# A change to a kernel

A Trainium2 kernel in raw Bass. Each change is traced through the code before it is run; then its result is given, and at the end why.

## The inputs

From the reference program:

~~~python
kernel_name = 'mk_conv_seq_d1_conv_nchw16_5d5294'
~~~

The reference program's inputs, by name, type and shape:

~~~text
x: float32 [16, 16, 197, 768]
L0_conv_down_w: float32 [192, 768]
L0_conv_down_b: float32 [192]
L0_conv_ldw_w: float32 [192, 1, 3, 3]
L0_conv_lpw_w: float32 [192, 192]
L0_conv_lnorm_g: float32 [192]
L0_conv_lnorm_b: float32 [192]
L0_conv_tdw_w: float32 [192, 1, 3]
L0_conv_tpw_w: float32 [192, 192]
L0_conv_tmlp_w1: float32 [384, 192]
L0_conv_tmlp_b1: float32 [384]
L0_conv_tmlp_w2: float32 [192, 384]
L0_conv_tmlp_b2: float32 [192]
L0_conv_tnorm_g: float32 [192]
L0_conv_tnorm_b: float32 [192]
L0_conv_attn_in_w: float32 [576, 192]
L0_conv_attn_in_b: float32 [576]
L0_conv_attn_out_w: float32 [192, 192]
L0_conv_attn_out_b: float32 [192]
L0_conv_aproj_w: float32 [192, 192]
L0_conv_aproj_b: float32 [192]
L0_conv_anorm_g: float32 [192]
L0_conv_anorm_b: float32 [192]
L0_conv_gate_w1: float32 [192, 384]
L0_conv_gate_b1: float32 [192]
L0_conv_gate_w2: float32 [576, 192]
L0_conv_gate_b2: float32 [576]
L0_conv_up_w: float32 [768, 192]
L0_conv_up_b: float32 [768]
L0_conv_cls_w: float32 [768, 192]
L0_conv_cls_b: float32 [768]
~~~

## The kernel

This version passes the check below. Parts that the changes do not touch are left out, as marked.

~~~python
from contextlib import ExitStack
import concourse.bass as bass
from concourse import mybir
F32 = mybir.dt.float32
U32 = mybir.dt.uint32
ACT = mybir.ActivationFunctionType
ALU = mybir.AluOpType
AX = mybir.AxisListType
B, T, SIDE, C, A = 16, 16, 14, 768, 192
HW = SIDE * SIDE
PT = 2 * HW
HA = A // 2
KC = C // 128
PAIRS = T // 2
NPAIR = B * PAIRS
HID = 2 * A
KH = HID // 128
TOPK, HEADS = 8, 4
DH = A // HEADS
NANC = T * TOPK
EPS = 1e-5
PITCH = SIDE + 1
FP = PITCH * PITCH
GUARD = PITCH + 1
ROWS = 2 * SIDE + 1
SPAN = ROWS * PITCH
# ... lines 27 to 40 left out
NSETUP = 2 * A + 2 * HID
CHAIN = {
# ... lines 43 to 49 left out
def after(engine, clip, step):
    steps = CHAIN[engine]
    return clip * len(steps) + (steps.index(step) + 1)
def build(nc, xp, xcls, wdown, w96, wsetup, wcls, w2, aout, v96, v48, v128, consts, out, outcls):
    ds = bass.ds
    with ExitStack() as ctx:
        def sb(name, shape, dt=F32):
            return ctx.enter_context(nc.sbuf_tensor(name, shape, dt))
        def sem(name):
            return ctx.enter_context(nc.semaphore(name))
        WD = sb("WD", [128, KC, A])
        W = sb("W", [HA, NW96])
        W1P = sb("W1P", [HA, 2, HID])
        W2 = sb("W2", [128, KH, A])
        AOUT = sb("AOUT", [DH, HEADS, A])
        VA = sb("VA", [HA, NV96])
        VH = sb("VH", [DH, 3, HEADS])
        VP = sb("VP", [128, KH + 2 * KC])
        CST = sb("CST", [128, 2, 128])
        ONES = sb("ONES", [HA, 128])
        EPSC = sb("EPSC", [HA, 1])
        WARM = sb("WARM", [HA, 1])
        WM = sb("WM", [128, 8])
# ... lines 73 to 78 left out
        LPW, UP, AIN = wt("lpw", A), wt("up", C), wt("attn_in", 3 * A)
        APR, GW1, GW2 = wt("aproj", A), wt("gate1", A), wt("gate2", 3 * A)
        LDW = vec("ldw").rearrange("p (h k) -> p h k", k=9)
        TDW = vec("tdw").rearrange("p (h k) -> p h k", k=3)
        IDENT, MASK = CST[:, 0, :], CST[:, 1, :]
        XA = sb("XA", [128, KC, PT])
        XC = sb("XC", [128, KC, PT])
        PH = sb("PH", [HA, 2, GUARD + 4 * FP + 2])
        DL = sb("DL", [HA, 2, T + 2, HW])
        NRM = sb("NRM", [HA, 4, PAIRS, PT])
        CV = sb("CV", [HA, 2, 2 * FP])
        TV = sb("TV", [HA, 2, PT])
        GL = sb("GL", [HA, 2, PT])
        H1 = sb("H1", [128, KH, PT])
        AD = sb("AD", [HA, 2, PT])
        PD = sb("PD", [HA, 2, 2, PT])
        ADS = sb("ADS", [HA, PT])
        SQ = sb("SQ", [HA, 2, PT])
        SQS = sb("SQS", [HA, 2, PT])
        RY = sb("RY", [HA, 2, PT])
        RT = sb("RT", [HA, 2, PT])
        FT = sb("FT", [HA, 2, PT])
        FU = sb("FU", [HA, 2, 2, PT])
        FS = sb("FS", [HA, 2, B * T])
        MX = sb("MX", [1, 2, TOPK])
        IDN = sb("IDN", [1, 2 * TOPK], U32)
        IDX = sb("IDX", [1, 2 * PAIRS, 2 * TOPK], U32)
        DPS = sb("DPS", [HA, 2, 2, PAIRS])
        G = sb("G", [HA, 2, 2, NANC])
        TOK = sb("TOK", [HA, 2, NANC])
        QH = sb("QH", [DH, HEADS, NANC])
        KHD = sb("KHD", [DH, HEADS, NANC])
        VV = sb("VV", [NANC, A])
        S = sb("S", [NANC, HEADS, NANC])
        ST = sb("ST", [NANC, HEADS, NANC])
        SM = sb("SM", [NANC, 3, HEADS])
        OH = sb("OH", [DH, HEADS, NANC])
        A1 = sb("A1", [HA, 2, NANC])
        A2 = sb("A2", [HA, 2, NANC])
        XCN = sb("XCN", [HA, 2, NANC])
        ASQ = sb("ASQ", [HA, 2, NANC])
        AY = sb("AY", [HA, NANC])
        AT = sb("AT", [HA, NANC])
        Z = sb("Z", [HA, 2, NANC])
        GIN = sb("GIN", [HA, 4])
        GH = sb("GH", [HA, 2])
        GT = sb("GT", [HA, 6])
        GM = sb("GM", [HA, 2])
        GG = sb("GG", [HA, 6])
        GB = sb("GB", [HA, 6])
        GC = sb("GC", [HA, 2])
        PS = ctx.enter_context(nc.psum_tensor("PS", [128, 8, 512], F32))
# ... lines 131 to 141 left out
        delta_ready = sem("delta_ready")
# ... lines 143 to 153 left out
        local_out = sem("local_out")
# ... lines 155 to 158 left out
        w2_done = sem("w2_done")
        trans_out = sem("trans_out")
# ... lines 161 to 170 left out
        scattered = sem("scattered")
# ... lines 172 to 176 left out
        chain_dve = sem("chain_dve")
# ... lines 178 to 183 left out
        WEIGHT_LOADS = 10
# ... lines 185 to 187 left out
        HK = KC // 2
        def halves(bank, n=PT, p=HA):
# ... lines 190 to 202 left out
        def _(sp):
# ... lines 204 to 221 left out
            AHEAD = PAIRS + 2
# ... lines 223 to 244 left out
        def _(pe):
            setup = XC[0:HA].rearrange("p k n -> p (k n)")
            TPW = setup[:, 0:2 * A].rearrange("p (h c) -> p h c", h=2)
# ... lines 248 to 264 left out
            def down_start(s):
                pe.wait_ge(h_ready, KH * s)
            def down_blocks(s, blocks):
                for k in blocks:
                    if k % HK == 0:
                        pe.wait_ge(xa_loaded[k // HK], 16 * s + 16)
                    for m in range(2):
                        mm = nc.tensor.matmul(PS[0:HA, m, 0:PT], WD[:, k, HA * m:HA * m + HA], XA[:, k, :],
                                              start=(k == 0), stop=(k == KC - 1))
                    if k % HK == HK - 1:
                        mm.then_inc(xa_used, 1)
            def down(s):
                down_start(s)
                down_blocks(s, range(KC))
            def local(s):
                pe.wait_ge(conv_gelu, 2 * s + 2)
                pe.wait_ge(trans_out, 2 * s + 1)
                for m in range(2):
                    for h in range(2):
                        mm = nc.tensor.matmul(PS[0:HA, 2 + m, 0:PT], LPW[:, h, HA * m:HA * m + HA], GL[:, h, :],
                                              start=(h == 0), stop=(h == 1))
                mm.then_inc(lpw_done, 1)
            def salience(s):
                pe.wait_ge(abs_summed, s + 1)
                pe.wait_ge(newton_a, s)
                nc.tensor.matmul(PS[0:1, 7, 0:PT], ONES[:, 0:1], ADS[:], start=True, stop=True).then_inc(sal_ready, 1)
            def hidden(s, blocks=range(KH), with_a=True):
                if blocks[0] == 0:
                    pe.wait_ge(tconv_gelu, s + 1)
                    if with_a:
                        pe.wait_ge(ph_ready, 2 * s + 4)
                    pe.wait_ge(newton_a, s + 1)
                for m in blocks:
                    for h in range(2):
                        mm = nc.tensor.matmul(PS[:, (0, 1, 6)[m], 0:PT], W1P[:, h, 128 * m:128 * m + 128], TV[:, h, :],
                                              start=(h == 0), stop=(h == 1))
                    mm.then_inc(w1_done, 1)
            def transition(s):
                pe.wait_ge(local_out, s + 1)
                for k in range(KH):
                    pe.wait_ge(h_ready, KH * s + (KH + k + 1))
                    for m in range(2):
                        mm = nc.tensor.matmul(PS[0:HA, 2 + m, 0:PT], W2[:, k, HA * m:HA * m + HA], H1[:, k, :],
                                              start=(k == 0), stop=(k == KH - 1))
                mm.then_inc(w2_done, 1)
            def stats(s, with_a=True):
                for n in range(2):
                    pe.wait_ge(sq_summed, 2 * s + (n + 2))
                    if n and with_a:
                        pe.wait_ge(topk_step, 5 * s + 10)
                    mm = nc.tensor.matmul(PS[0:HA, 6 + n, 0:PT], ONES[:, 0:HA], SQS[:, n, :], start=True, stop=True)
                mm.then_inc(stats_done, 1)
            def up_block(k, m):
                pe.wait_ge(resid, KC * k + (m + 1))
                for h in range(2):
                    mm = nc.tensor.matmul(PS[:, 4 + m % 2, 0:PT], UP[:, h, 128 * m:128 * m + 128],
                                          FU[:, k & 1, h, :], start=(h == 0), stop=(h == 1))
                mm.then_inc(up_done, 1)
            def up(k):
                pe.wait_ge(scattered, k + 2)
                for m in range(KC):
                    up_block(k, m)
            def up_after_chain(k, c):
                pe.wait_ge(scattered, k + 2)
                for m, step in ((0, "gate2"), (1, "newton1")):
                    pe.wait_ge(chain_dve, after("dve", c, step))
                    up_block(k, m)
                for m in range(2, KC):
                    up_block(k, m)
            def heads(c):
                if not isinstance(c, int) or c:
                    pe.wait_ge(resid, KC * PAIRS * c - (KC - 2))
                pe.wait_ge(chain_dve, after("dve", c, "tok"))
                for part in range(2):
                    for hd in range(HEADS):
                        col = part * A + hd * DH
                        for h in range(2):
                            mm = nc.tensor.matmul(PS[0:DH, 4 + part, hd * NANC:(hd + 1) * NANC], AIN[:, h, col:col + DH],
                                                  TOK[:, h, :], start=(h == 0), stop=(h == 1))
                mm.then_inc(chain_pe, 1)
            def values(c):
                pe.wait_ge(chain_dve, after("dve", c, "q"))
                for h in range(2):
                    mm = nc.tensor.matmul(PS[:, 4, 0:A], TOK[:, h, :], AIN[:, h, 2 * A:3 * A], start=(h == 0), stop=(h == 1))
                mm.then_inc(chain_pe, 1)
            def scores(c):
                pe.wait_ge(chain_dve, after("dve", c, "k"))
                for hd in range(HEADS):
                    mm = nc.tensor.matmul(PS[:, 5, hd * NANC:(hd + 1) * NANC], QH[:, hd, :], KHD[:, hd, :], start=True, stop=True)
                mm.then_inc(chain_pe, 1)
            def turn(c):
                pe.wait_ge(chain_act, after("act", c, "v"))
                pe.wait_ge(chain_dve, after("dve", c, "prob"))
                for hd in range(HEADS):
                    mm = nc.tensor.transpose(PS[:, 4, hd * NANC:(hd + 1) * NANC], S[:, hd, :], IDENT)
                mm.then_inc(chain_pe, 1)
            def mix(c):
                pe.wait_ge(chain_dve, after("dve", c, "turned"))
                for hd in range(HEADS):
                    mm = nc.tensor.matmul(PS[0:DH, 5, hd * NANC:(hd + 1) * NANC], VV[:, hd * DH:(hd + 1) * DH], ST[:, hd, :],
                                          start=True, stop=True)
                mm.then_inc(chain_pe, 1)
            def attn_out(c):
                pe.wait_ge(chain_dve, after("dve", c, "mixed"))
                for m in range(2):
                    for hd in range(HEADS):
                        mm = nc.tensor.matmul(PS[0:HA, 4, m * NANC:(m + 1) * NANC], AOUT[:, hd, HA * m:HA * m + HA],
                                              OH[:, hd, :], start=(hd == 0), stop=(hd == HEADS - 1))
                mm.then_inc(chain_pe, 1)
            def anchors(c):
                pe.wait_ge(chain_dve, after("dve", c, "out"))
                for m in range(2):
                    for h in range(2):
                        mm = nc.tensor.matmul(PS[0:HA, 5, m * NANC:(m + 1) * NANC], APR[:, h, HA * m:HA * m + HA],
                                              A1[:, h, :], start=(h == 0), stop=(h == 1))
                mm.then_inc(chain_pe, 1)
            def mean_gate1(c):
                pe.wait_ge(chain_dve, after("dve", c, "ap_scaled"))
                for h in range(2):
                    nc.tensor.matmul(PS[0:HA, 4, 0:NANC], ONES[:, 0:HA], A2[:, h, :], start=(h == 0), stop=(h == 1))
                for m in range(2):
                    for q in range(4):
                        mm = nc.tensor.matmul(PS[0:HA, 4, 256 + m:257 + m], GW1[:, q, HA * m:HA * m + HA],
                                              GIN[:, q:q + 1], start=(q == 0), stop=(q == 3))
                mm.then_inc(chain_pe, 1)
            def anchor_var(c):
                pe.wait_ge(chain_act, after("act", c, "square"))
                for h in range(2):
                    mm = nc.tensor.matmul(PS[0:HA, 5, 0:NANC], ONES[:, 0:HA], ASQ[:, h, :], start=(h == 0), stop=(h == 1))
                mm.then_inc(chain_pe, 1)
            def gate2(c):
                pe.wait_ge(chain_act, after("act", c, "gelu"))
                for q in range(6):
                    for h in range(2):
                        mm = nc.tensor.matmul(PS[0:HA, 4, 300 + q:301 + q], GW2[:, h, HA * q:HA * q + HA], GH[:, h:h + 1],
                                              start=(h == 0), stop=(h == 1))
                mm.then_inc(chain_pe, 1)
            def upper_half(s):
                local(s - 1)
                hidden(s - 1, (0,))
                salience(s)
                hidden(s - 1, (1, 2))
                transition(s - 1)
            def first_pair(b):
                s, c = b * PAIRS, b - 1
                down_start(s)
                down_blocks(s, (0, 1, 2))
                heads(c)
                down_blocks(s, (3,))
                values(c)
                scores(c)
                down_blocks(s, (4, 5))
                turn(c)
                stats(s - 2)
                mix(c)
                local(s - 1)
                attn_out(c)
                hidden(s - 1, (0,))
                anchors(c)
                salience(s)
                hidden(s - 1, (1, 2))
                mean_gate1(c)
                transition(s - 1)
                anchor_var(c)
                gate2(c)
            def other_pairs(b):
                with pe.Fori(1, PAIRS) as j:
                    s = b * PAIRS + j
                    k = s - (PAIRS + 1)
                    down_start(s)
                    down_blocks(s, (0, 1))
                    pe.wait_ge(scattered, k + 2)
                    for m in range(4):
                        up_block(k, m)
                        if m == 1:
                            stats(s - 2)
                        if m < 3:
                            down_blocks(s, (m + 2,))
                    down_blocks(s, (5,))
                    up_block(k, 4)
                    up_block(k, 5)
                    upper_half(s)
            down(0)
            salience(0)
# ... lines 449 to 451 left out
                down(j)
                stats(j - 2)
                upper_half(j)
            first_pair(1)
            with pe.Fori(2, B) as b:
                other_pairs(b - 1)
                first_pair(b)
                up_after_chain((b - 1) * PAIRS - 1, b - 1)
            other_pairs(B - 1)
            s, c = NPAIR, B - 1
            heads(c)
            values(c)
            scores(c)
            stats(s - 2, False)
            turn(c)
            local(s - 1)
            mix(c)
            hidden(s - 1, (0, 1, 2), False)
            attn_out(c)
            transition(s - 1)
            anchors(c)
            mean_gate1(c)
            stats(s - 1, False)
            anchor_var(c)
            gate2(c)
            up_after_chain(s - PAIRS - 1, c)
            with pe.Fori(NPAIR - PAIRS, NPAIR) as k:
                up(k)
            pe.wait_ge(cls_loaded, 32)
            pe.wait_ge(cls_mean, 1)
            WC = XC[0:HA].rearrange("p k n -> p (k n)")[:, 0:2 * C].rearrange("p (h n) -> p h n", h=2)
            for m in range(KC):
                pe.wait_ge(resid, KC * NPAIR + 2)
                if m >= 2:
                    pe.wait_ge(cls_out, m - 1)
# ... lines 487 to 491 left out
        def _(act):
# ... lines 493 to 498 left out
            def take_ph(s, j):
                act.wait_ge(xa_used, 2 * s + 4)
                hold(act, delta_ready, 2 * s)
                for h in range(2):
                    nc.scalar.activation(window(PH, h, ph_base(j & 1)),
                                         PS[0:HA, h, 0:PT].rearrange("p (f r c) -> p f r c", f=2, c=SIDE),
                                         ACT.Identity, bias=vec("down_b")[:, h:h + 1]).then_inc(ph_ready, 1)
            def take_abs(s, b, j):
                act.wait_ge(delta_ready, 2 * s + 2)
                hold(act, abs_summed, s)
                for h in range(2):
                    nc.scalar.activation(AD[:, h, :], DL[:, h, ds(2 * j + 1, 2), :].rearrange("p f n -> p (f n)"), ACT.Abs,
                                         accum_out=DPS[:, h, b & 1, ds(j, 1)]).then_inc(abs_ready, 1)
            def take_local(s, j):
                act.wait_ge(lpw_done, s + 1)
                hold(act, fused, s + 1)
                nc.scalar.activation(NRM[:, 0:2, j, :], halves(2), ACT.Identity).then_inc(local_out, 1)
                act.wait_ge(local_out, s + 1)
                hold(act, sq_summed, 2 * s + 1)
                nc.scalar.activation(SQ[:], NRM[:, 0:2, j, :], ACT.Square).then_inc(sq_ready, 1)
            def tconv_gelu_of(s):
                act.wait_ge(tconv_taps, 6 * s + 6)
                nc.scalar.activation(TV[:], TV[:], ACT.Gelu).then_inc(tconv_gelu, 1)
            def hidden_gelus(s):
                act.wait_ge(w2_done, s + 1)
                for m in range(KH):
                    act.wait_ge(w1_done, KH * s + (m + 2))
                    nc.scalar.activation(H1[:, m, :], PS[:, (0, 1, 6)[m], 0:PT], ACT.Gelu,
                                         bias=VP[:, m:m + 1]).then_inc(h_ready, 1)
            def take_transition(s, j):
                hold(act, w2_done, s + 2)
                for h in range(2):
                    nc.scalar.activation(NRM[:, 2 + h, j, :], PS[0:HA, 2 + h, 0:PT], ACT.Identity,
                                         bias=vec("mlp_b2")[:, h:h + 1]).then_inc(trans_out, 1)
                act.wait_ge(trans_out, 2 * s + 3)
                hold(act, sq_summed, 2 * s + 2)
                nc.scalar.activation(SQ[:], NRM[:, 2:4, j, :], ACT.Square).then_inc(sq_ready, 1)
            def conv_gelus(s):
                act.wait_ge(conv_taps, 18 * s + 18)
                act.wait_ge(lpw_done, s)
                for h in range(2):
                    nc.scalar.activation(GL[:, h, :].rearrange("p (f r c) -> p f r c", f=2, c=SIDE),
                                         window(CV, h, 0), ACT.Gelu).then_inc(conv_gelu, 1)
            def gelu_table():
                nc.scalar.activation(WARM[:], EPSC[:], ACT.Gelu)
            def rsqrts(s):
                act.wait_ge(stats_done, s + 2)
                act.wait_ge(normed, s + 1)
                act.wait_ge(normed_trans, s + 1)
                nc.scalar.activation(RY[:], halves(6), ACT.Abs_reciprocal_sqrt, bias=EPSC[:]).then_inc(rs_first, 1)
                act.wait_ge(rs_first, s + 1)
                nc.scalar.activation(RT[:], RY[:], ACT.Square).then_inc(rs_square, 1)
# ... lines 551 to 555 left out
            def take_values(c):
                act.wait_ge(chain_pe, after("pe", c, "v"))
                nc.scalar.activation(VV[:], PS[:, 4, 0:A], ACT.Identity).then_inc(chain_act, 1)
            def attn_exp(c):
                act.wait_ge(chain_dve, after("dve", c, "shifted"))
                nc.scalar.activation(S[:], S[:], ACT.Exp).then_inc(chain_act, 1)
            def anchor_squares(c):
                act.wait_ge(chain_dve, after("dve", c, "centred"))
                nc.scalar.activation(ASQ[:], XCN[:], ACT.Square).then_inc(chain_act, 1)
            def gate_gelu(c):
                act.wait_ge(chain_dve, after("dve", c, "gate1"))
                nc.scalar.activation(GH[:], GH[:], ACT.Gelu).then_inc(chain_act, 1)
            def gate_exp(c):
                act.wait_ge(chain_dve, after("dve", c, "gshift"))
                nc.scalar.activation(GT[:], GT[:], ACT.Exp).then_inc(chain_act, 1)
            def anchor_rsqrt(c):
                act.wait_ge(chain_pe, after("pe", c, "var"))
                nc.scalar.activation(AY[:], PS[0:HA, 5, 0:NANC], ACT.Abs_reciprocal_sqrt, bias=EPSC[:]).then_inc(chain_act, 1)
                act.wait_ge(chain_act, after("act", c, "rsqrt"))
                nc.scalar.activation(AT[:], AY[:], ACT.Square).then_inc(chain_act, 1)
            def first_pair(b):
                s, c = b * PAIRS, b - 1
                take_values(c)
                attn_exp(c)
                take_ph(s, 0)
                rsqrts(s - 2)
                conv_gelus(s - 1)
                take_abs(s, b, 0)
                tconv_gelu_of(s - 1)
                take_local(s - 1, PAIRS - 1)
                hidden_gelus(s - 1)
                anchor_squares(c)
                gate_gelu(c)
                take_transition(s - 1, PAIRS - 1)
                gate_exp(c)
                anchor_rsqrt(c)
                act.wait_ge(chain_dve, after("dve", c, "const2"))
                weigh(s - PAIRS, 0)
            def pair(s, b, j):
                take_ph(s, j)
                conv_gelus(s - 1)
                take_abs(s, b, j)
                tconv_gelu_of(s - 1)
                take_local(s - 1, j - 1)
                hidden_gelus(s - 1)
                take_transition(s - 1, j - 1)
            def other_pairs(b):
                with act.Fori(1, PAIRS) as j:
                    s = b * PAIRS + j
                    weigh(s - PAIRS, j)
                    rsqrts(s - 2)
                    gelu_table()
                    pair(s, b, j)
# ... lines 609 to 625 left out
            take_local(s - 1, PAIRS - 1)
            hidden_gelus(s - 1)
            take_transition(s - 1, PAIRS - 1)
            anchor_squares(c)
            gate_gelu(c)
            rsqrts(s - 1)
            gate_exp(c)
            anchor_rsqrt(c)
            act.wait_ge(chain_dve, after("dve", c, "const2"))
            with act.Fori(0, PAIRS) as j:
                weigh(NPAIR - PAIRS + j, j)
        @block.gpsimd
        def _(pool):
# ... lines 639 to 644 left out
            def sum_abs(s):
                pool.wait_ge(abs_ready, 2 * s + 2)
                pool.wait_ge(sal_ready, s)
                nc.gpsimd.tensor_tensor(ADS[:], AD[:, 0, :], AD[:, 1, :], ALU.add).then_inc(abs_summed, 1)
            def sum_squares(s, n):
                pool.wait_ge(sq_ready, 2 * s + (n + 1))
                pool.wait_ge(stats_done, s + 1)
                nc.gpsimd.tensor_tensor(SQS[:, n, :], SQ[:, 0, :], SQ[:, 1, :], ALU.add).then_inc(sq_summed, 1)
            def tokens(k):
                for f in range(2):
# ... lines 655 to 675 left out
            def first_pair(b):
                s = b * PAIRS
                sum_abs(s)
                sum_squares(s - 1, 0)
                norm_transition(s - 2, PAIRS - 2)
                gather(s, b, 0)
                sum_squares(s - 1, 1)
                scatter(s - PAIRS, 0)
            def other_pairs(b):
                with pool.Fori(1, PAIRS) as j:
                    s = b * PAIRS + j
                    scatter(s - PAIRS, j)
                    sum_abs(s)
                    sum_squares(s - 1, 0)
                    norm_transition(s - 2, (j + (PAIRS - 2)) & (PAIRS - 1))
                    gather(s, b, j)
                    sum_squares(s - 1, 1)
# ... lines 693 to 716 left out
        def _(dve):
# ... lines 718 to 740 left out
            def delta(s, b, j):
                dve.wait_ge(ph_ready, 2 * s + 2)
                here = ph_base(j & 1)
                before = here if isinstance(j, int) and j == 0 else ph_base(1 - (j & 1)) + FP
                for f, prev in ((0, before), (1, here)):
                    v.tensor_tensor(DL[:, :, ds(2 * j + 1 + f, 1), :].rearrange("p h f (r c) -> p h (f r) c", c=SIDE),
                                    frame2(PH, here + f * FP), frame2(PH, prev), ALU.subtract).then_inc(delta_ready, 1)
            def anchor_source(s, j):
                dve.wait_ge(gathered, s)
                for f in range(2):
                    dve.wait_ge(delta_ready, 2 * s + (f + 1))
                    v.tensor_tensor(PD[:, s & 1, :, f * HW:(f + 1) * HW].rearrange("p h (r c) -> p h r c", c=SIDE),
                                    frame2(PH, ph_base(j & 1) + f * FP),
                                    DL[:, :, ds(2 * j + 1 + f, 1), :].rearrange("p h f (r c) -> p h (f r) c", c=SIDE),
                                    ALU.add).then_inc(ph_delta, 1)
            def tconv(s, j, taps, with_a=True):
                for k in taps:
                    if k == 0:
                        dve.wait_ge(w1_done, KH * s + 1)
                        dve.wait_ge(delta_ready, 2 * s + 2)
                    if k == 2 and with_a:
                        dve.wait_ge(delta_ready, 2 * s + 4)
                    for h in range(2):
                        src = DL[:, h, ds(2 * j + k, 2), :].rearrange("p f n -> p (f n)")
                        if k == 0:
# ... lines 766 to 770 left out
                        tap.then_inc(tconv_taps, 1)
            def conv_taps_of(s, j, first, last):
                for step in range(first, last):
                    k, h = step // 2, step % 2
                    src = rows(PH, h, ph_base(j & 1) + (k // 3 - 1) * PITCH + (k % 3 - 1))
                    dst = rows(CV, h, 0)
                    if k == 0:
                        if h == 0:
                            dve.wait_ge(conv_gelu, 2 * s)
                        tap = v.tensor_scalar(dst, src, LDW[:, h, 0:1], None, ALU.mult)
                    else:
                        dve.wait_ge(conv_taps, 18 * s + (step - 1))
                        tap = v.scalar_tensor_tensor(out=dst, in0=src, scalar=LDW[:, h, k:k + 1], in1=dst,
                                                     op0=ALU.mult, op1=ALU.add)
                    tap.then_inc(conv_taps, 1)
            def frame_sums(k):
                dve.wait_ge(scattered, k + 2)
                v.tensor_reduce(FS[:, :, ds(2 * k, 2)], FU[:, k & 1, :, :].rearrange("p h (f n) -> p h f n", f=2), AX.X, ALU.add).then_inc(frames_summed, 1)
            def residual(k, m):
                dve.wait_ge(up_done, KC * k + (m + 1 + 2 * KC))
                if m % HK == 0:
                    dve.wait_ge(xc_loaded[m // HK], 16 * k + 16)
                v.scalar_tensor_tensor(out=XC[:, m, :], in0=PS[:, 4 + m % 2, 0:PT], scalar=VP[:, KH + m:KH + m + 1],
                                       in1=XC[:, m, :], op0=ALU.add, op1=ALU.add).then_inc(resid, 1)
            def topk(s):
                hold(dve, sal_ready, s + 1)
                for f in range(2):
                    sal = PS[0:1, 7, f * HW:(f + 1) * HW]
                    v.max(MX[:, f, :], sal).then_inc(topk_step, 1)
                for f in range(2):
                    sal = PS[0:1, 7, f * HW:(f + 1) * HW]
                    hold(dve, topk_step, 5 * s + 2)
                    v.max_index(IDN[:, f * TOPK:(f + 1) * TOPK], MX[:, f, :], sal).then_inc(topk_step, 1)
                dve.wait_ge(topk_step, 5 * s + 4)
                v.tensor_copy(IDX[0:1, s & (2 * PAIRS - 1), :], IDN[:]).then_inc(topk_step, 1)
            def fuse(k, j):
                dve.wait_ge(up_done, KC * k + KC)
                dve.wait_ge(frames_summed, k + 1)
                for h in range(2):
                    dve.wait_ge(weighted, 2 * k + (h + 1))
                    last = v.scalar_tensor_tensor(out=FU[:, k & 1, h, :], in0=NRM[:, h, j, :], scalar=GG[:, h:h + 1],
                                                  in1=FT[:, h, :], op0=ALU.mult, op1=ALU.add)
                last.then_inc(fused, 1)
            def newton_start(s):
                dve.wait_ge(rs_square, s + 1)
                v.scalar_tensor_tensor(out=RT[:], in0=halves(6), scalar=EPSC[:], in1=RT[:],
                                       op0=ALU.add, op1=ALU.mult).then_inc(newton_a, 1)
            def newton_end(s, j):
                dve.wait_ge(newton_a, s + 2)
                v.tensor_scalar(RT[:], RT[:], -0.5, 1.5, ALU.mult, ALU.add).then_inc(newton_b, 1)
                dve.wait_ge(newton_b, s + 1)
                v.tensor_tensor(RY[:], RY[:], RT[:], ALU.mult).then_inc(newton_c, 1)
                dve.wait_ge(newton_c, s + 1)
                at = NRM[:, 0:2, j, :]
                v.tensor_tensor(at, at, RY[:, 0:1, :].to_broadcast([HA, 2, PT]), ALU.mult).then_inc(normed, 1)
            def link(instruction, c, step):
                instruction.then_inc(chain_dve, 1)
                dve.wait_ge(chain_dve, after("dve", c, step))
            def clip_delta(c):
                link(v.tensor_reduce(GIN[:, 0:2], DPS[:, :, c & 1, :], AX.X, ALU.add), c, "dp")
                link(v.tensor_scalar(GIN[:, 0:2], GIN[:, 0:2], 1.0 / (T * HW), None, ALU.mult), c, "dp_scaled")
                dve.wait_ge(gathered, PAIRS * c + (PAIRS + 1))
                link(v.tensor_copy(TOK[:], G[:, c & 1, :, :]), c, "tok")
            def take_heads(c):
                dve.wait_ge(chain_pe, after("pe", c, "qk"))
                for part, dst, step in ((0, QH, "q"), (1, KHD, "k")):
                    link(v.tensor_tensor(dst[:], PS[0:DH, 4 + part, 0:HEADS * NANC].rearrange("p (h n) -> p h n", h=HEADS),
                                         VH[:, part, :].unsqueeze(2).to_broadcast([DH, HEADS, NANC]), ALU.add), c, step)
            def softmax_top(c):
                dve.wait_ge(chain_pe, after("pe", c, "scores"))
                link(v.scalar_tensor_tensor(out=S[:], in0=PS[:, 5, 0:HEADS * NANC].rearrange("p (h n) -> p h n", h=HEADS),
                                            scalar=float(DH) ** -0.5,
                                            in1=MASK.unsqueeze(1).to_broadcast([NANC, HEADS, NANC]),
                                            op0=ALU.mult, op1=ALU.add), c, "masked")
                link(v.tensor_reduce(SM[:, 0, :], S[:], AX.X, ALU.max), c, "max")
                link(v.tensor_tensor(S[:], S[:], SM[:, 0, :].unsqueeze(2).to_broadcast([NANC, HEADS, NANC]),
                                     ALU.subtract), c, "shifted")
            def softmax_end(c):
                dve.wait_ge(chain_act, after("act", c, "exp"))
                link(v.tensor_reduce(SM[:, 1, :], S[:], AX.X, ALU.add), c, "sum")
                link(v.reciprocal(SM[:, 2, :], SM[:, 1, :]), c, "recip")
                link(v.tensor_tensor(S[:], S[:], SM[:, 2, :].unsqueeze(2).to_broadcast([NANC, HEADS, NANC]),
                                     ALU.mult), c, "prob")
            def take_turned(c):
                dve.wait_ge(chain_pe, after("pe", c, "turned"))
                link(v.tensor_copy(ST[:], PS[:, 4, 0:HEADS * NANC].rearrange("p (h n) -> p h n", h=HEADS)), c, "turned")
            def take_mixed(c):
                dve.wait_ge(chain_pe, after("pe", c, "mixed"))
                link(v.tensor_tensor(OH[:], PS[0:DH, 5, 0:HEADS * NANC].rearrange("p (h n) -> p h n", h=HEADS),
                                     VH[:, 2, :].unsqueeze(2).to_broadcast([DH, HEADS, NANC]), ALU.add), c, "mixed")
            def take_projected(c, bank, dst, bias, step):
                dve.wait_ge(chain_pe, after("pe", c, step))
                link(v.tensor_tensor(dst[:], PS[0:HA, bank, 0:2 * NANC].rearrange("p (h n) -> p h n", h=2),
                                     vec(bias).unsqueeze(2).to_broadcast([HA, 2, NANC]), ALU.add), c, step)
            def take_anchors(c):
                take_projected(c, 5, A2, "proj_b", "anchor")
                link(v.tensor_reduce(GIN[:, 2:4], A2[:], AX.X, ALU.add), c, "ap")
                link(v.tensor_scalar(GIN[:, 2:4], GIN[:, 2:4], 1.0 / NANC, None, ALU.mult), c, "ap_scaled")
            def centre(c):
                dve.wait_ge(chain_pe, after("pe", c, "mean_gate1"))
                link(v.tensor_tensor(XCN[:], A2[:], PS[0:HA, 4, 0:NANC].unsqueeze(1).to_broadcast([HA, 2, NANC]),
                                     ALU.subtract), c, "centred")
                link(v.tensor_tensor(GH[:], vec("gate_b1"), PS[0:HA, 4, 256:258], ALU.add), c, "gate1")
            three = [HA, 3, 2]
            g3 = GT[:].rearrange("p (g h) -> p g h", h=2)
            def gates_top(c):
                dve.wait_ge(chain_pe, after("pe", c, "gate2"))
                link(v.tensor_tensor(GT[:], vec("gate_b2"), PS[0:HA, 4, 300:306], ALU.add), c, "gate2")
                link(v.tensor_tensor(GM[:], GT[:, 0:2], GT[:, 2:4], ALU.max), c, "gmax1")
                link(v.tensor_tensor(GM[:], GM[:], GT[:, 4:6], ALU.max), c, "gmax2")
                link(v.tensor_tensor(g3, g3, GM[:].unsqueeze(1).to_broadcast(three), ALU.subtract), c, "gshift")
            def gates_end(c):
                dve.wait_ge(chain_act, after("act", c, "gate_exp"))
                link(v.tensor_tensor(GM[:], GT[:, 0:2], GT[:, 2:4], ALU.add), c, "gsum1")
                link(v.tensor_tensor(GM[:], GM[:], GT[:, 4:6], ALU.add), c, "gsum2")
                link(v.reciprocal(GM[:], GM[:]), c, "grecip")
                link(v.tensor_tensor(g3, g3, GM[:].unsqueeze(1).to_broadcast(three), ALU.mult), c, "gates")
                link(v.tensor_tensor(GG[:], GT[:], vec("gain"), ALU.mult), c, "gains")
                link(v.tensor_tensor(GB[:], GT[:], vec("beta"), ALU.mult), c, "betas")
                link(v.tensor_tensor(GC[:], GB[:, 0:2], GB[:, 2:4], ALU.add), c, "const1")
                link(v.tensor_tensor(GC[:], GC[:], GB[:, 4:6], ALU.add), c, "const2")
            def anchor_norm(c):
                dve.wait_ge(chain_act, after("act", c, "rsqrt_sq"))
                link(v.scalar_tensor_tensor(out=AT[:], in0=PS[0:HA, 5, 0:NANC], scalar=EPSC[:], in1=AT[:],
                                            op0=ALU.add, op1=ALU.mult), c, "newton1")
                link(v.tensor_scalar(AT[:], AT[:], -0.5, 1.5, ALU.mult, ALU.add), c, "newton2")
                link(v.tensor_tensor(AY[:], AY[:], AT[:], ALU.mult), c, "newton3")
                dve.wait_ge(scattered, PAIRS * c + 1)
                link(v.tensor_tensor(Z[:], XCN[:], AY[:].unsqueeze(1).to_broadcast([HA, 2, NANC]), ALU.mult), c, "znorm")
                link(v.tensor_tensor(Z[:], Z[:], GG[:, 4:6].unsqueeze(2).to_broadcast([HA, 2, NANC]), ALU.mult), c, "z")
            def first_pair(b, with_up):
                s, c = b * PAIRS, b - 1
                conv_taps_of(s - 1, 1, 0, 7)
                clip_delta(c)
                take_heads(c)
                conv_taps_of(s - 1, 1, 7, 9)
                softmax_top(c)
                conv_taps_of(s - 1, 1, 9, 11)
                softmax_end(c)
                conv_taps_of(s - 1, 1, 11, 13)
                take_turned(c)
                conv_taps_of(s - 1, 1, 13, 16)
                take_mixed(c)
                conv_taps_of(s - 1, 1, 16, 18)
                take_projected(c, 4, A1, "out_b", "out")
                tconv(s - 1, PAIRS - 1, (0, 1))
                newton_start(s - 2)
                delta(s, b, 0)
                tconv(s - 1, PAIRS - 1, (2,))
                take_anchors(c)
                anchor_source(s, 0)
                centre(c)
                newton_end(s - 2, PAIRS - 2)
                gates_top(c)
                topk(s)
                gates_end(c)
                anchor_norm(c)
                fuse(s - PAIRS, 0)
                if with_up:
                    for m in range(KC):
                        residual(s - PAIRS - 1, m)
                    frame_sums(s - PAIRS - 1)
            def other_pairs(b):
                with dve.Fori(1, PAIRS) as j:
                    s = b * PAIRS + j
                    k = s - (PAIRS + 1)
                    conv_taps_of(s - 1, j - 1, 0, 10)
                    for m in range(4):
                        if m == 1:
                            fuse(s - PAIRS, j)
                        residual(k, m)
                        conv_taps_of(s - 1, j - 1, 2 * m + 10, 2 * m + 12)
                    newton_start(s - 2)
                    tconv(s - 1, j - 1, (0, 1))
                    delta(s, b, j)
                    tconv(s - 1, j - 1, (2,))
                    residual(k, 4)
                    residual(k, 5)
                    anchor_source(s, j)
                    frame_sums(k)
                    newton_end(s - 2, (j + (PAIRS - 2)) & (PAIRS - 1))
                    topk(s)
# ... lines 953 to 976 left out
            clip_delta(c)
            take_heads(c)
            softmax_top(c)
            softmax_end(c)
            newton_start(s - 2)
            take_turned(c)
            conv_taps_of(s - 1, 1, 0, 18)
            tconv(s - 1, PAIRS - 1, (0, 1, 2), False)
            take_mixed(c)
            newton_end(s - 2, PAIRS - 2)
            take_projected(c, 4, A1, "out_b", "out")
            take_anchors(c)
            centre(c)
            newton_start(s - 1)
            newton_end(s - 1, PAIRS - 1)
            gates_top(c)
            gates_end(c)
            anchor_norm(c)
            fuse(NPAIR - PAIRS, 0)
            for m in range(KC):
                residual(NPAIR - PAIRS - 1, m)
            frame_sums(NPAIR - PAIRS - 1)
            with dve.Fori(1, PAIRS) as j:
                k = NPAIR - PAIRS + j
                fuse(k, j)
# ... lines 1002 to 1006 left out
            frame_sums(NPAIR - 1)
            dve.wait_ge(frames_summed, NPAIR + 2)
            v.tensor_scalar(FS[:], FS[:], 1.0 / HW, None, ALU.mult).then_inc(cls_mean, 1)
            XK = XA[:].rearrange("p k n -> p (k n)")[:, 0:KC * B * T].rearrange("p (k n) -> p k n", k=KC)
            dve.wait_ge(cls_loaded, 32)
            for m in range(KC):
                dve.wait_ge(cls_mm, m + 1)
                v.scalar_tensor_tensor(out=XK[:, m, :], in0=PS[:, 4 + m % 2, 0:B * T],
                                       scalar=VP[:, KH + KC + m:KH + KC + m + 1], in1=XK[:, m, :],
                                       op0=ALU.add, op1=ALU.add).then_inc(cls_out, 1)
def kernel(**inputs):
    import numpy as np
# ... lines 1019 to 1052 left out
    args = [nc.dram_tensor(k, v.shape, F32, kind="ExternalInput").ap() for k, v in arrays.items()]
    args.append(nc.dram_tensor("out", (NPAIR, 128, KC, PT), F32, kind="ExternalOutput").ap())
    args.append(nc.dram_tensor("outcls", (128, KC * B * T), F32, kind="ExternalOutput").ap())
# ... lines 1056 to 1061 left out
~~~

## The check

Each version is built for the chip and then run in the instruction-level simulator with its race detector on. The run must end, and the outputs must be finite and agree with the reference within bounds. A version can fail by a data race, a semaphore race, a deadlock, NaN or inf, wrong values, a read of memory that it has not written, or a refusal by the build. The simulator fills memory that was never written with NaN and refuses most reads of bytes that still belong to an earlier tile.

## Change 1, to the kernel above

~~~diff
--- before.py
+++ after.py
@@ -299,14 +299,16 @@
                         mm = nc.tensor.matmul(PS[:, (0, 1, 6)[m], 0:PT], W1P[:, h, 128 * m:128 * m + 128], TV[:, h, :],
                                               start=(h == 0), stop=(h == 1))
                     mm.then_inc(w1_done, 1)
-            def transition(s):
-                pe.wait_ge(local_out, s + 1)
-                for k in range(KH):
+            def transition(s, blocks=range(KH)):
+                if blocks[0] == 0:
+                    pe.wait_ge(local_out, s + 1)
+                for k in blocks:
                     pe.wait_ge(h_ready, KH * s + (KH + k + 1))
                     for m in range(2):
                         mm = nc.tensor.matmul(PS[0:HA, 2 + m, 0:PT], W2[:, k, HA * m:HA * m + HA], H1[:, k, :],
                                               start=(k == 0), stop=(k == KH - 1))
-                mm.then_inc(w2_done, 1)
+                if blocks[-1] == KH - 1:
+                    mm.then_inc(w2_done, 1)
             def stats(s, with_a=True):
                 for n in range(2):
                     pe.wait_ge(sq_summed, 2 * s + (n + 2))
@@ -314,23 +316,20 @@
                         pe.wait_ge(topk_step, 5 * s + 10)
                     mm = nc.tensor.matmul(PS[0:HA, 6 + n, 0:PT], ONES[:, 0:HA], SQS[:, n, :], start=True, stop=True)
                 mm.then_inc(stats_done, 1)
-            def up_block(k, m):
+            def up_block(k, m, bank=4):
                 pe.wait_ge(resid, KC * k + (m + 1))
                 for h in range(2):
-                    mm = nc.tensor.matmul(PS[:, 4 + m % 2, 0:PT], UP[:, h, 128 * m:128 * m + 128],
+                    mm = nc.tensor.matmul(PS[:, bank + m % 2, 0:PT], UP[:, h, 128 * m:128 * m + 128],
                                           FU[:, k & 1, h, :], start=(h == 0), stop=(h == 1))
                 mm.then_inc(up_done, 1)
             def up(k):
                 pe.wait_ge(scattered, k + 2)
                 for m in range(KC):
                     up_block(k, m)
-            def up_after_chain(k, c):
-                pe.wait_ge(scattered, k + 2)
-                for m, step in ((0, "gate2"), (1, "newton1")):
-                    pe.wait_ge(chain_dve, after("dve", c, step))
-                    up_block(k, m)
-                for m in range(2, KC):
-                    up_block(k, m)
+            def up_in_chain(k, m):
+                if m == 0:
+                    pe.wait_ge(trans_out, 2 * k + (2 * PAIRS + 3))
+                up_block(k, m, 2)
             def heads(c):
                 if not isinstance(c, int) or c:
                     pe.wait_ge(resid, KC * PAIRS * c - (KC - 2))
@@ -405,28 +404,39 @@
                 salience(s)
                 hidden(s - 1, (1, 2))
                 transition(s - 1)
-            def first_pair(b):
+            def chain_end(c, with_up=True):
+                k = c * PAIRS - 1
+                ups = (lambda blocks: [up_in_chain(k, m) for m in blocks]) if with_up else (lambda blocks: None)
+                attn_out(c)
+                if with_up:
+                    pe.wait_ge(scattered, k + 2)
+                ups((0,))
+                anchors(c)
+                ups((1,))
+                mean_gate1(c)
+                ups((2,))
+                anchor_var(c)
+                gate2(c)
+                ups((3, 4, 5))
+            def first_pair(b, with_up=True):
                 s, c = b * PAIRS, b - 1
                 down_start(s)
-                down_blocks(s, (0, 1, 2))
+                down_blocks(s, (0, 1, 2, 3))
                 heads(c)
-                down_blocks(s, (3,))
+                stats(s - 2)
+                down_blocks(s, (4,))
                 values(c)
                 scores(c)
-                down_blocks(s, (4, 5))
-                turn(c)
-                stats(s - 2)
-                mix(c)
+                down_blocks(s, (5,))
                 local(s - 1)
-                attn_out(c)
                 hidden(s - 1, (0,))
-                anchors(c)
                 salience(s)
                 hidden(s - 1, (1, 2))
-                mean_gate1(c)
-                transition(s - 1)
-                anchor_var(c)
-                gate2(c)
+                turn(c)
+                transition(s - 1, (0,))
+                mix(c)
+                transition(s - 1, (1, 2))
+                chain_end(c, with_up)
             def other_pairs(b):
                 with pe.Fori(1, PAIRS) as j:
                     s = b * PAIRS + j
@@ -434,15 +444,15 @@
                     down_start(s)
                     down_blocks(s, (0, 1))
                     pe.wait_ge(scattered, k + 2)
-                    for m in range(4):
+                    up_block(k, 0)
+                    down_blocks(s, (2,))
+                    up_block(k, 1)
+                    stats(s - 2)
+                    down_blocks(s, (3,))
+                    up_block(k, 2)
+                    down_blocks(s, (4, 5))
+                    for m in (3, 4, 5):
                         up_block(k, m)
-                        if m == 1:
-                            stats(s - 2)
-                        if m < 3:
-                            down_blocks(s, (m + 2,))
-                    down_blocks(s, (5,))
-                    up_block(k, 4)
-                    up_block(k, 5)
                     upper_half(s)
             down(0)
             salience(0)
@@ -452,29 +462,23 @@
                 down(j)
                 stats(j - 2)
                 upper_half(j)
-            first_pair(1)
+            first_pair(1, False)
             with pe.Fori(2, B) as b:
                 other_pairs(b - 1)
                 first_pair(b)
-                up_after_chain((b - 1) * PAIRS - 1, b - 1)
             other_pairs(B - 1)
             s, c = NPAIR, B - 1
             heads(c)
             values(c)
             scores(c)
             stats(s - 2, False)
+            local(s - 1)
             turn(c)
-            local(s - 1)
+            hidden(s - 1, (0, 1, 2), False)
             mix(c)
-            hidden(s - 1, (0, 1, 2), False)
-            attn_out(c)
             transition(s - 1)
-            anchors(c)
-            mean_gate1(c)
             stats(s - 1, False)
-            anchor_var(c)
-            gate2(c)
-            up_after_chain(s - PAIRS - 1, c)
+            chain_end(c)
             with pe.Fori(NPAIR - PAIRS, NPAIR) as k:
                 up(k)
             pe.wait_ge(cls_loaded, 32)
@@ -575,18 +579,19 @@
                 nc.scalar.activation(AT[:], AY[:], ACT.Square).then_inc(chain_act, 1)
             def first_pair(b):
                 s, c = b * PAIRS, b - 1
+                rsqrts(s - 2)
                 take_values(c)
-                attn_exp(c)
+                gelu_table()
                 take_ph(s, 0)
-                rsqrts(s - 2)
                 conv_gelus(s - 1)
                 take_abs(s, b, 0)
                 tconv_gelu_of(s - 1)
+                attn_exp(c)
                 take_local(s - 1, PAIRS - 1)
                 hidden_gelus(s - 1)
+                take_transition(s - 1, PAIRS - 1)
                 anchor_squares(c)
                 gate_gelu(c)
-                take_transition(s - 1, PAIRS - 1)
                 gate_exp(c)
                 anchor_rsqrt(c)
                 act.wait_ge(chain_dve, after("dve", c, "const2"))
@@ -594,8 +599,8 @@
             def pair(s, b, j):
                 take_ph(s, j)
                 conv_gelus(s - 1)
+                tconv_gelu_of(s - 1)
                 take_abs(s, b, j)
-                tconv_gelu_of(s - 1)
                 take_local(s - 1, j - 1)
                 hidden_gelus(s - 1)
                 take_transition(s - 1, j - 1)
@@ -626,9 +631,9 @@
             take_local(s - 1, PAIRS - 1)
             hidden_gelus(s - 1)
             take_transition(s - 1, PAIRS - 1)
+            rsqrts(s - 1)
             anchor_squares(c)
             gate_gelu(c)
-            rsqrts(s - 1)
             gate_exp(c)
             anchor_rsqrt(c)
             act.wait_ge(chain_dve, after("dve", c, "const2"))
@@ -759,7 +764,7 @@
                         dve.wait_ge(w1_done, KH * s + 1)
                         dve.wait_ge(delta_ready, 2 * s + 2)
                     if k == 2 and with_a:
-                        dve.wait_ge(delta_ready, 2 * s + 4)
+                        dve.wait_ge(delta_ready, 2 * s + 3)
                     for h in range(2):
                         src = DL[:, h, ds(2 * j + k, 2), :].rearrange("p f n -> p (f n)")
                         if k == 0:
@@ -786,11 +791,11 @@
             def frame_sums(k):
                 dve.wait_ge(scattered, k + 2)
                 v.tensor_reduce(FS[:, :, ds(2 * k, 2)], FU[:, k & 1, :, :].rearrange("p h (f n) -> p h f n", f=2), AX.X, ALU.add).then_inc(frames_summed, 1)
-            def residual(k, m):
+            def residual(k, m, bank=4):
                 dve.wait_ge(up_done, KC * k + (m + 1 + 2 * KC))
                 if m % HK == 0:
                     dve.wait_ge(xc_loaded[m // HK], 16 * k + 16)
-                v.scalar_tensor_tensor(out=XC[:, m, :], in0=PS[:, 4 + m % 2, 0:PT], scalar=VP[:, KH + m:KH + m + 1],
+                v.scalar_tensor_tensor(out=XC[:, m, :], in0=PS[:, bank + m % 2, 0:PT], scalar=VP[:, KH + m:KH + m + 1],
                                        in1=XC[:, m, :], op0=ALU.add, op1=ALU.add).then_inc(resid, 1)
             def topk(s):
                 hold(dve, sal_ready, s + 1)
@@ -898,51 +903,60 @@
                 dve.wait_ge(scattered, PAIRS * c + 1)
                 link(v.tensor_tensor(Z[:], XCN[:], AY[:].unsqueeze(1).to_broadcast([HA, 2, NANC]), ALU.mult), c, "znorm")
                 link(v.tensor_tensor(Z[:], Z[:], GG[:, 4:6].unsqueeze(2).to_broadcast([HA, 2, NANC]), ALU.mult), c, "z")
+            def chain_end(c, with_up=True):
+                def add(*blocks):
+                    for m in blocks:
+                        if with_up:
+                            residual(c * PAIRS - 1, m, 2)
+                take_projected(c, 4, A1, "out_b", "out")
+                add(0)
+                take_anchors(c)
+                add(1)
+                centre(c)
+                add(2)
+                gates_top(c)
+                add(3)
+                gates_end(c)
+                anchor_norm(c)
+                fuse(c * PAIRS, 0)
+                add(4, 5)
+                if with_up:
+                    frame_sums(c * PAIRS - 1)
             def first_pair(b, with_up):
                 s, c = b * PAIRS, b - 1
-                conv_taps_of(s - 1, 1, 0, 7)
+                conv_taps_of(s - 1, 1, 0, 11)
                 clip_delta(c)
+                conv_taps_of(s - 1, 1, 11, 13)
                 take_heads(c)
-                conv_taps_of(s - 1, 1, 7, 9)
+                conv_taps_of(s - 1, 1, 13, 18)
                 softmax_top(c)
-                conv_taps_of(s - 1, 1, 9, 11)
-                softmax_end(c)
-                conv_taps_of(s - 1, 1, 11, 13)
-                take_turned(c)
-                conv_taps_of(s - 1, 1, 13, 16)
-                take_mixed(c)
-                conv_taps_of(s - 1, 1, 16, 18)
-                take_projected(c, 4, A1, "out_b", "out")
+                newton_start(s - 2)
                 tconv(s - 1, PAIRS - 1, (0, 1))
-                newton_start(s - 2)
                 delta(s, b, 0)
                 tconv(s - 1, PAIRS - 1, (2,))
-                take_anchors(c)
                 anchor_source(s, 0)
-                centre(c)
                 newton_end(s - 2, PAIRS - 2)
-                gates_top(c)
+                softmax_end(c)
                 topk(s)
-                gates_end(c)
-                anchor_norm(c)
-                fuse(s - PAIRS, 0)
-                if with_up:
-                    for m in range(KC):
-                        residual(s - PAIRS - 1, m)
-                    frame_sums(s - PAIRS - 1)
+                take_turned(c)
+                take_mixed(c)
+                chain_end(c, with_up)
             def other_pairs(b):
                 with dve.Fori(1, PAIRS) as j:
                     s = b * PAIRS + j
                     k = s - (PAIRS + 1)
                     conv_taps_of(s - 1, j - 1, 0, 10)
-                    for m in range(4):
-                        if m == 1:
-                            fuse(s - PAIRS, j)
-                        residual(k, m)
-                        conv_taps_of(s - 1, j - 1, 2 * m + 10, 2 * m + 12)
+                    residual(k, 0)
+                    conv_taps_of(s - 1, j - 1, 10, 12)
+                    fuse(s - PAIRS, j)
+                    residual(k, 1)
+                    conv_taps_of(s - 1, j - 1, 12, 15)
+                    residual(k, 2)
+                    conv_taps_of(s - 1, j - 1, 15, 18)
                     newton_start(s - 2)
                     tconv(s - 1, j - 1, (0, 1))
                     delta(s, b, j)
+                    residual(k, 3)
                     tconv(s - 1, j - 1, (2,))
                     residual(k, 4)
                     residual(k, 5)
@@ -977,25 +991,16 @@
             clip_delta(c)
             take_heads(c)
             softmax_top(c)
+            conv_taps_of(s - 1, 1, 0, 18)
+            newton_start(s - 2)
+            tconv(s - 1, PAIRS - 1, (0, 1, 2), False)
             softmax_end(c)
-            newton_start(s - 2)
             take_turned(c)
-            conv_taps_of(s - 1, 1, 0, 18)
-            tconv(s - 1, PAIRS - 1, (0, 1, 2), False)
+            newton_end(s - 2, PAIRS - 2)
             take_mixed(c)
-            newton_end(s - 2, PAIRS - 2)
-            take_projected(c, 4, A1, "out_b", "out")
-            take_anchors(c)
-            centre(c)
             newton_start(s - 1)
             newton_end(s - 1, PAIRS - 1)
-            gates_top(c)
-            gates_end(c)
-            anchor_norm(c)
-            fuse(NPAIR - PAIRS, 0)
-            for m in range(KC):
-                residual(NPAIR - PAIRS - 1, m)
-            frame_sums(NPAIR - PAIRS - 1)
+            chain_end(c)
             with dve.Fori(1, PAIRS) as j:
                 k = NPAIR - PAIRS + j
                 fuse(k, j)
~~~

### Trace

1. Hunks in order.
 - `transition` takes `blocks`: banks 2, 3, `local_out`, `h_ready`, `w2_done`.
 - `up_block` takes `bank`; `up_after_chain`, with its two `chain_dve` waits, becomes `up_in_chain` on banks 2, 3, waiting on `trans_out`.
 - PE `chain_end` is new; PE `first_pair`, `other_pairs` and the tail are reordered (`stats`, `turn`, `mix`, `local`, `hidden`).
 - ACT `first_pair`, `pair` and tail are reordered; a `gelu_table()` is added, writing WARM.
 - `tconv` tap 2 waits for `2 * s + 3` instead of `2 * s + 4`.
 - `residual` takes `bank`; DVE `chain_end` is new; DVE `first_pair`, `other_pairs` and tail are reordered.

2. Split `transition`. KH = 3, so `(0,)` carries the `local_out` wait and `(1, 2)` ends with the `w2_done` increment. The default `range(KH)` does both. Between the parts `mix` writes bank 5 with `start=True`. Could that disturb the open groups in banks 2, 3? The Trainium skill's PSUM page says a first matmul clears bits in its own 2 KiB bank only, so the partial sums keep accumulating.

3. Banks 2, 3 taken by up blocks. At s = 16 (b = 2, c = 1), k = 7. The wait is `trans_out >= 2*7+19 = 33`. `take_transition(15)` itself waits for `2*15+3 = 33` after its two increments. So both of ACT's reads of banks 2 and 3 are complete. At the tail, k = 119 gives 257 = 2*127+3, the same relation. Blocks m >= 2 wait on `resid`.

4. Base of `resid`: the wait for linear block n is n+1, and two blocks may be open per bank pair, so the count after residual n is n+3. For k = 7, m = 2 (n = 44) the wait is 45, reached after n = 42, residual (7,0), the previous reader of bank 2. The DVE reads with `residual(c * PAIRS - 1, m, 2)`, so bank and parity agree.

5. Who stops the next `local(16)` from overwriting banks 2, 3 while residuals (7,4) and (7,5) read them? `local` waits only on `conv_gelu` and `trans_out`. But the next pair, s = 17, first issues `up_block(8, 0)` with `resid >= 49` (n = 46, block (7,4)) and `up_block(8, 1)` with 50 (n = 47, block (7,5)). `upper_half` follows on the same PE stream. The tail has no later `local`.

6. Removed `chain_dve` waits "gate2" and "newton1" protected banks 4 and 5. Now the next writer of bank 4 is `up_block(8, 0)`, held until residual (7,4). On the DVE, `add(4, 5)` stands after `gates_top`, `gates_end`, `anchor_norm`; `link` waits for each of these on completion. Both bank reads therefore precede that increment. For `first_pair(1, False)` there is no residual: `up_block(0, 0)` has `scattered >= 2`, which an unchanged path already used there; scatter's own waits are left out, but its input FU comes from `fuse`, behind `anchor_norm`. Heads at c = 1 wait `resid >= 44`, reached after n = 41, the end of k = 6, the last user of banks 4, 5 before it.

7. Chain counts. PE order is still heads, values, scores, turn, mix, out, anchors, mean_gate1, var, gate2. ACT keeps v, exp, square, gelu, gate_exp, rsqrt, rsqrt_sq. DVE keeps its sequence. Hence `after` numbers still name the same instructions.

8. Deadlock in `first_pair`, s = 16. ACT starts with `rsqrts(14)`, needing `stats_done` 16. PE runs down 0..3, `heads` (DVE "tok", after conv taps 0..10, gathered from the last pair), then `stats(14)`, whose `topk_step` 80 comes from `topk(15)` earlier. PE `values` and `scores` need q and k only. Down block 5 then frees `take_ph(16)`. DVE: `softmax_top`, `newton_start(14)` from `rsqrts`, taps, `delta(16)` from `take_ph`. ACT: `conv_gelus(15)`, `take_abs`, `tconv_gelu_of`, then exp. DVE `softmax_end` waits for exp with nothing unmet before it. PE `local`, `hidden`, `salience` need these and `sum_abs`; `topk(16)` follows `softmax_end`.

9. Continuing: PE `turn` needs "prob", which precedes `topk` and has no need of `transition`. `mix` needs "turned", after `topk`, whose `salience` is already issued. ACT finishes hidden gelus and `take_transition(15)` once PE finishes blocks 1, 2. Up 0 then passes; DVE `add(0)` precedes `take_anchors`, while PE issues up 0 before `anchors`. Up 2 needs residual 0, up 3 residual 1, up 4 residual 2, up 5 residual 3; residual 3 comes after `gates_top`, and gate2 is issued before up 3. No cycle forms.

10. `xc_loaded` is needed earlier in the chain. The load for k = s-9 is also consumed mid-pair in `other_pairs`, before down is complete, so its schedule there is already that early; the SP lines are left out.

11. `other_pairs`: up 5 waits residual 3, which sits after `delta(s)`, which needs `take_ph(s)`, which needs all down blocks. PE issues down 4, 5 before ups 3..5, and `stats` before that. This closes. ACT's swap of `take_abs` and `tconv_gelu_of` only asks for tap 2, after residual 3 on the DVE, which needs up 3.

12. Tap 2 wait. It reads DL slots `2j+2`, `2j+3`. Pair j writes slots 2j+1, 2j+2; the next pair's f = 0 writes 2j+3. `delta(s)` ends at 2s+2, so the f = 0 increment of s+1 is 2s+3: exactly the slot read. For j = 7 slot 17 is the padding and the new clip writes 1, 2. `anchor_source` has its own waits.

13. Other reuse. `stats(14)` issued earlier writes bank 6: PE had waited `h_ready` for all of `hidden_gelus(14)` in `transition(14)`. Block 2 of `hidden` and `salience` wait `newton_a` 16, after the DVE read. FU[1] is rewritten by `fuse(9)` only at `up_done` 60, the last up of k = 7, and after its frame sums.

14. Tail: `stats(127)` follows `transition`, so bank 6 has been drained by `h_ready`; `rsqrts(127)` needs `newton_end(126)`, placed before `newton_start(127)`. `newton_start(127)` precedes `chain_end` on the DVE and PE runs `stats` before `attn_out`. ACT's earlier tail is left out; the old DVE order forced exp before `conv_gelus`, which fits the new one.

15. Weighing: no race, cycle or miscount appeared. The riskiest access is the up output in banks 2 and 3 against ACT's transition read and the next `local`; `pe.wait_ge(trans_out, 2 * k + (2 * PAIRS + 3))` and the following `resid` wait in `up_block` close it. The forecast is a pass, with remaining doubt in the omitted tails.

Verdict before the run: it passes the check (chance of passing: 85 in 100).

### Result

The version passed the check.

## Why change 1 passed

A near version deadlocked:

~~~text
DeadlockException: Deadlock detected!
simulate(): machine quiescent with 6 timeline(s) still parked — deadlock:
  Core 0: ACT waits for DVE, DVE waits for PE, PE waits for ACT.
  The program has branches, so an instruction said to be still to come may never run.
  Core 0: ACT is stuck at I-2049 (EventSemaphore, just before kernel.py:544): conv_taps (Sem121) is 2286 and must be >= 2304. DVE I-8405 (TensorScalarPtr, kernel.py:785) would add 1, but comes 2 instructions after I-8402, where DVE is stuck; 17 more instructions would add to it.
[cut]
~~~

From that version to this one:

~~~diff
--- before.py
+++ after.py
@@ -992,9 +992,9 @@
             take_heads(c)
             softmax_top(c)
+            conv_taps_of(s - 1, 1, 0, 18)
+            newton_start(s - 2)
+            tconv(s - 1, PAIRS - 1, (0, 1, 2), False)
             softmax_end(c)
-            newton_start(s - 2)
             take_turned(c)
-            conv_taps_of(s - 1, 1, 0, 18)
-            tconv(s - 1, PAIRS - 1, (0, 1, 2), False)
             newton_end(s - 2, PAIRS - 2)
             take_mixed(c)
~~~

The tight place is the tail after the last pair, where the change puts PE's `local(s - 1)` ahead of `turn(c)`. With s = 128, `local` waits for `conv_gelu` 256. `conv_gelus(127)` waits for `conv_taps` 18·127 + 18 = 2304. All 18 taps must therefore precede any DVE wait on `turn`. The moved `conv_taps_of(s - 1, 1, 0, 18)`, now directly after `softmax_top(c)`, ensures this.

In the near version `take_turned(c)` stood before those taps. Its message shows ACT held at `conv_taps` 2286 = 18·127, with one tap plus 17 more still to come: the whole last set. It states that DVE waits for PE and PE for ACT. The likely waits are `take_turned`'s on `chain_pe` and `local`'s on `conv_gelu`; the message as printed names neither. `softmax_end` is not the likely stop, since its wait is on ACT.

The kernel before the change had the same DVE order up to and including those taps, but PE ran `turn(c)` before `local(s - 1)`, which broke the cycle. The rule comes from the code and the message: instructions in one engine's stream behind an unmet wait cannot supply what that wait needs.

On a chip. No chip run of this version is shown, and a pass in the simulator leaves that open.

The trace in hindsight. The forecast was right. Steps 8 and 9 decided it for `first_pair`, and steps 3 to 6 for the moved banks; their counts recompute (33, 257, 45, 49, 50, 44, 80). The gap is step 14: it treats the tail's `stats`, `rsqrts` and Newton order but never sets `local` before `turn` against the DVE's taps, where the near version deadlocked. Its inference that exp precedes `conv_gelus` holds, since the old DVE order put `softmax_end` before the taps. Step 15 names banks 2 and 3 as riskiest, not this cycle. Steps 6, 10, 12 and 14 lean on left-out scatter, loads, padding and ACT's tail; the pass settles those doubts for the simulator only.

To carry over. When a change reorders one engine's stream in an unrolled tail, rerun that tail's waits across all engines separately from the loop body: here moving `local` before `turn` on PE required the DVE's taps before `take_turned`.
